# A change to a kernel

A Trainium2 kernel in raw Bass. Each change is traced through the code before it is run; then its result is given, and at the end why.

## The inputs

From the reference program:

~~~python
kernel_name = 'mk_adaln_ffn_d2_seqx_r4_989cb8'
~~~

The reference program's inputs, by name, type and shape:

~~~text
x: float32 [32, 64, 1024]
itok_B_8_3872: int32 [32]
itok_B_14_62: int32 [32]
L0_cond_log_dt: float32 [64]
L0_cond_C: float32 [64, 64, 2]
L0_cond_log_A_real: float32 [64, 64]
L0_cond_A_imag: float32 [64, 64]
L0_cond_D: float32 [64]
L0_ffn_qweight: int32 [8, 1024, 32]
L0_ffn_lut4: float32 [1024, 16]
L0_ffn_lut8: float32 [1024, 256]
L0_ffn_bias: float32 [1024]
L1_cond_W: float32 [1024, 1024]
L1_cond_b: float32 [1024]
L1_cond_lora_A: float32 [64, 1024, 16]
L1_cond_lora_B: float32 [64, 1024, 16]
L1_ffn_W: float32 [1024, 1024]
L1_ffn_b: float32 [1024]
L1_ffn_A: float32 [1024, 32]
L1_ffn_Bmat: float32 [32, 1024]
L1_ffn_LiMEs: float32 [8, 32]
~~~

## The kernel

This version passes the check below. Parts that the changes do not touch are left out, as marked.

~~~python
from contextlib import ExitStack
import numpy as np
import concourse.bass as bass
from concourse import mybir
F32 = mybir.dt.float32
BF16 = mybir.dt.bfloat16
F32R = mybir.dt.float32r
I32 = mybir.dt.int32
I16 = mybir.dt.int16
U8 = mybir.dt.uint8
ALU = mybir.AluOpType
ACT = mybir.ActivationFunctionType
AX = mybir.AxisListType
P = 128
B, H, L = 32, 64, 1024
T = B * H
KC = L // P
N = 64
NQ = H // 4
TC = 512
NCH = T // TC
R0, R1_, E = 16, 32, 8
BC = TC // H
EST_T = 64.0
LORA_SCALE = 2.0
DELTA_SCALE = 0.5
TWO_PI = 6.283185
MAGIC = 12582912.0
KPAD = P + L
A17 = 17
LW = 3 * A17 + 1
SPLITS = ((0, 3), (3, 6), (6, 8))
NPAIR = 4
# ... lines 34 to 50 left out
def build_kernel(nc, a, out):
    k_pad = nc.dram_tensor("k_pad", (H, KPAD), F32).ap()
    code_lo = nc.dram_tensor("code_lo", (L, L), U8).ap()
    lut_parts = nc.dram_tensor("lut_parts", (L, 16 * LW), BF16).ap()
    x1_store = nc.dram_tensor("x1_store", (NCH, P, KC, TC), F32).ap()
    high_rows = nc.dram_tensor("high_rows", (T,), U8).ap()
    ctx = ExitStack()
    with ctx:
        ctx.enter_context(nc.allow_non_contiguous_dma(reason="biases and the skip weights: a few KB, once"))
        def sb(name, shape, dt):
            return ctx.enter_context(nc.sbuf_tensor(name, shape, dt))
        def sem(name):
            return ctx.enter_context(nc.semaphore(name))
# ... lines 64 to 75 left out
        with ExitStack() as layer0:
            w01 = layer0.enter_context(nc.sbuf_tensor("w01", [P, 2 * KC * L], F32))
            w2 = layer0.enter_context(nc.sbuf_tensor("w2", [P, KC * L], F32))
        hi_lo = sb("hi_lo", [P, 2 * KC * L], F32R)
        w_low = sb("w_low", [P, KC * L], F32R)
        ps = ctx.enter_context(nc.psum_tensor("ps", [P, 8, 512], F32))
        ident = cst[:, C_ID:C_ID + P]
        def cc(at, n=1):
            at = at if at < C_LORA else at - 512
            return cst[:, at:at + n]
# ... lines 86 to 127 left out
        w1t = w2[:, :].rearrange("p (k o) -> p k o", k=KC)
        mid = act[:, :, 0:T]
        w_hi = hi_lo[:, 0:KC * L].rearrange("p (k o) -> p k o", k=KC)
        w_lo = w_low[:, :].rearrange("p (k o) -> p k o", k=KC)
# ... lines 132 to 148 left out
        zp = r3[0:R1_, 0:T]
        bm = r3[0:R1_, T:T + L]
        wt = u[0:E, L:2 * L]
        stage = [v[:, TC * i:TC * i + TC] for i in range(2)]
        rows_out = tail.rearrange("p (t two) l -> p t two l", two=2)
        cst_in = sem("cst_in"); ssm_in = sem("ssm_in"); q_loaded = sem("q_loaded"); lut_loaded = sem("lut_loaded")
        len_in = sem("len_in"); d_in = sem("d_in"); bias_in = sem("bias_in")
        held = sem("held")
        dve = sem("dve"); pool = sem("pool")
        act_id = sem("act_id"); act_dup = sem("act_dup"); act_ex = sem("act_ex"); act_big = sem("act_big")
        act_code = sem("act_code"); pool_pow = sem("pool_pow"); pool_parts = sem("pool_parts"); act_shift = sem("act_shift")
        act_lo = sem("act_lo"); code_t_ready = sem("code_t_ready")
        dve_lo = sem("dve_lo"); dve_ssm = sem("dve_ssm"); dve_k = sem("dve_k")
        pe_dup = sem("pe_dup"); pe_code = sem("pe_code"); pe_k = sem("pe_k")
        masks_ready = sem("masks_ready"); p_ready = sem("p_ready"); qc_ready = sem("qc_ready")
        k_stored = sem("k_stored"); lo_stored = sem("lo_stored"); parts_stored = sem("parts_stored")
        xq_in = sem("xq_in"); toe_hi_in = sem("toe_hi_in"); toe_lo_in = sem("toe_lo_in"); conv_hi = sem("conv_hi"); rep_in = [sem("rep_in0"), sem("rep_in1")]; lp_in = sem("lp_in")
        xm_done = sem("xm_done"); lb_done = sem("lb_done"); oh_done = sem("oh_done")
        px_full = sem("px_full"); px_free = sem("px_free"); conv_done = sem("conv_done"); ys_done = sem("ys_done")
        sq_done = sem("sq_done"); unit_done = sem("unit_done");
        mux = [sem("mux%d" % n) for n in range(4)]; mux_free = sem("mux_free"); bits_done = sem("bits_done")
        high_done = sem("high_done"); high_out = sem("high_out"); high_in = sem("high_in"); xr_in = sem("xr_in")
        l0_full = sem("l0_full"); l0_free = sem("l0_free"); l0_sel = sem("l0_sel"); l0_pick = sem("l0_pick"); xt_full = sem("xt_full")
        xres_full = sem("xres_full"); w1_in = sem("w1_in"); w1_full = sem("w1_full"); w1_free = sem("w1_free")
        x1_out = sem("x1_out"); x1_in = sem("x1_in"); x_used = sem("x_used"); w_split = sem("w_split")
        split_hi = sem("split_hi"); split_lo = sem("split_lo"); w_rounded = sem("w_rounded")
        ids_in = sem("ids_in"); aw_in = sem("aw_in"); lmask_in = sem("lmask_in"); la_in = sem("la_in"); lbn_in = sem("lbn_in")
        aw_full = sem("aw_full"); aw_done = sem("aw_done"); bt_full = sem("bt_full"); bt_done = sem("bt_done")
        in_full = sem("in_full"); in_done = sem("in_done"); c_full = sem("c_full"); c_free = sem("c_free")
        zh_full = sem("zh_full"); zh_done = sem("zh_done")
        g_full = sem("g_full"); g_dve = sem("g_dve"); g_act = sem("g_act"); w2_in = [sem("w2_in%d" % n) for n in range(5)]
        w2_full = sem("w2_full"); w2_free = sem("w2_free"); bm_in = sem("bm_in")
        f_full = sem("f_full"); f_free = sem("f_free"); st_used = sem("st_used"); row_free = sem("row_free")
        out_done = sem("out_done")
        block = ctx.enter_context(nc.Block())
        @block.sync
        def _(sp):
            sp.dma_start(cst[:, 0:P], a["cst"][:, 0:P]).then_inc(cst_in, 16)
            sp.dma_start(cst[:, P:C_END - 512], a["cst"][:, 640:C_END]).then_inc(cst_in, 16)
            for b in range(8):
                sp.dma_start(q_in[:, :, b, :], a["L0_ffn_qweight"][b].rearrange("(o p) w -> p o w", p=P)
                             ).then_inc(q_loaded, 16)
            sp.dma_start(ids[:, :], a["itok_B_14_62"].rearrange("(one b) -> one b", one=1)).then_inc(ids_in, 16)
            sp.dma_start(frow, a["feature_rows"].partition_broadcast(P)).then_inc(len_in, 16)
            for hh in range(4):
                sp.dma_start(lens_i[32 * hh:32 * hh + 32, :],
                             a["itok_B_8_3872"].rearrange("(b one) -> b one", one=1)).then_inc(len_in, 16)
            sp.dma_start(lut_in, a["L0_ffn_lut8"].rearrange("(o p) (a b) -> p o a b", p=P, a=16)).then_inc(lut_loaded, 16)
            sp.dma_start(lut4_in, a["L0_ffn_lut4"].rearrange("(o p) b -> p o b", p=P)).then_inc(lut_loaded, 16)
# ... lines 198 to 211 left out
            toe_src = bass.AP(k_pad.tensor, 1, [[4 * KPAD, NQ], [1, P], [KPAD, 4], [1, L]])
            with sp.Fori(0, NQ) as q:
                sp.wait_ge(xm_done, q + 1)
                for hh in range(4):
                    sp.dma_start(xq[32 * hh:32 * hh + 32], x_h[bass.ds(q * 4 + hh, 1)].rearrange("h b l -> (h b) l")
                                 ).then_inc(xq_in, 16)
                sp.wait_ge(lo_stored, 16)
                for half in range(2):
                    sp.wait_ge(oh_done, q * 4 + 2 * half + 2)
                    sp.sem_inc(held, 1)
                    for g in range(4):
                        sp.dma_start(rep[half][:, g // 2, (g % 2) * L:(g % 2 + 1) * L],
                                     lo_rep[bass.ds(q, 1), 4 * half + g]
                                     ).then_inc(rep_in[half], 16)
                sp.wait_ge(parts_stored, 16)
                sp.wait_ge(lb_done, q * 4 + 4)
                sp.sem_inc(held, 1)
                sp.dma_start(lp, lp_src[bass.ds(q, 1)]).then_inc(lp_in, 16)
                sp.wait_ge(k_stored, 80)
                for part, sem_in, used in ((1, toe_hi_in, conv_hi), (0, toe_lo_in, conv_done)):
                    sp.wait_ge(used, q + 1)
                    for hh in range(4):
                        sp.dma_start(toe[:, hh, 512 * part:512 * part + 512],
                                     toe_src[bass.ds(q, 1), :, hh, 512 * part:512 * part + 512]).then_inc(sem_in, 16)
            sp.wait_ge(high_done, 1)
            for hh in range(4):
# ... lines 238 to 243 left out
            x_rows = a["x"].rearrange("b h l -> (b h) l").rearrange("(c t p) l -> c p t l", c=NCH, p=P)
            with sp.Fori(0, NCH) as c:
                sp.wait_ge(xt_full, c * 8 + 8)
                sp.dma_start(xrow, x_rows[bass.ds(c, 1)]).then_inc(xr_in, 16)
                for s in range(2):
                    sp.wait_ge(w1_full, c * 4 + 2 * s + 2)
                    sp.dma_start(w_in, a["L1_cond_W"].rearrange("(n p) i -> n p i", p=P)[bass.ds(c * 2 + s, 1)]
                                 ).then_inc(w1_in, 16)
            sp.wait_ge(w1_full, 4 * NCH + 2)
            sp.wait_ge(ids_in, 16)
            lora_a = a["L1_cond_lora_A"].rearrange("n (k p) r -> n p k r", p=P)
            lora_b = a["L1_cond_lora_B"].rearrange("n (k p) r -> n p k r", p=P)
            with sp.Fori(0, NCH) as c:
                sp.wait_ge(l0_free, c * 8 + 10)
                sp.dma_start(x1_store[bass.ds(c, 1)].rearrange("c p k t -> (c p) k t"),
                             act[:, :, bass.ds(c * TC, TC)]).then_inc(x1_out, 16)
                sp.wait_ge(in_full, c + 1)
                who = []
                for n in range(BC):
                    who.append(sp.value_load(ids[0:1, bass.ds(c * BC + n, 1)], min_val=0, max_val=63))
                    sp.dma_start(la[:, :, R0 * n:R0 * n + R0], lora_a[bass.ds(who[n], 1)]).then_inc(la_in, 16)
                sp.wait_ge(xt_full, 8 * NCH + 8)
                sp.wait_ge(in_done, c + 1)
                sp.sem_inc(held, 1)
                sp.dma_start(lmask, a["cst"][:, C_LORA:C_LORA + TC]).then_inc(lmask_in, 16)
                sp.wait_ge(bt_full, c * 2 + 2)
                for n in range(BC):
                    sp.dma_start(lbn[:, :, R0 * n:R0 * n + R0], lora_b[bass.ds(who[n], 1)]).then_inc(lbn_in, 16)
            for n in range(KC):
                if n == 0:
                    sp.wait_ge(l0_free, 8 * NCH + 2)
                if n == 4:
                    sp.wait_ge(in_full, NCH + 1)
                if n >= 5:
                    sp.wait_ge(w2_full, 2 * n - 8)
                sp.dma_start(w_in2[n % 5], a["L1_ffn_W"][P * n:P * n + P, :].rearrange("p (b l) -> p b l", b=2)
                             ).then_inc(w2_in[n % 5], 16)
                if n == 4:
                    sp.wait_ge(c_full, 8 * NCH)
                    sp.wait_ge(zh_full, NCH)
                    sp.dma_start(bm, a["L1_ffn_Bmat"]).then_inc(bm_in, 16)
            o_rows = out.rearrange("b h l -> (b h) l").rearrange("(c t p) (two l) -> c p t two l", c=NCH, p=P, two=2)
            sp.wait_ge(x1_out, 16 * NCH)
            with sp.Fori(0, NCH) as c:
                sp.wait_ge(split_lo, c * 8 + 8 * NCH + 8)
                sp.dma_start(mid[:, :, bass.ds(c * TC, TC)], x1_store[bass.ds(c, 1)].rearrange("c p k t -> (c p) k t")
                             ).then_inc(x1_in, 16)
                sp.wait_ge(row_free, c * 8 + 12)
                for t in range(4):
                    sp.dma_start(o_rows[bass.ds(c, 1), :, t], rows_out[:, t]).then_inc(out_done, 16)
            sp.wait_ge(out_done, 64 * NCH + 64)
        @block.gpsimd
        def _(pl):
            pl.sem_inc(xm_done, 1)
            pl.sem_inc(lb_done, 4)
            pl.memset(zeros, 0.0).then_inc(pool, 1)
            pl.memset(d_col, 0.0).then_inc(pool, 1)
            pl.memset(small[:, 8:136], 1.0).then_inc(pool, 1)
            pl.memset(small[0:R1_, 3:4], 0.0).then_inc(pool, 1)
            pl.wait_ge(pool, 4)
            for hh in range(4):
                pl.dma_start(d_col[32 * hh:32 * hh + 1, :],
                             a["L0_cond_D"].rearrange("(q hh) -> hh q", hh=4)[hh:hh + 1, :]).then_inc(d_in, 16)
            def over(row, ramp):
                return sm[:, row].unsqueeze(2).broadcast_to([P, H, 32]), ramp.unsqueeze(1).broadcast_to([P, H, 32])
            pl.wait_ge(cst_in, 32)
            pl.wait_ge(dve_ssm, 1)
            pl.tensor_tensor(tp[0], *over(3, cc(C_R32, 32)), ALU.mult).then_inc(pool_pow, 1)
            pl.tensor_tensor(tp[1], *over(3, cc(C_R1, 32)), ALU.mult).then_inc(pool_pow, 1)
            pl.wait_ge(lut_loaded, 32)
            lut_t = lut_in.rearrange("p o a b -> p o b a")
            count = [4]
            def link(*instructions):
                for ins in instructions:
                    ins.then_inc(pool, 1)
                count[0] += len(instructions)
                pl.wait_ge(pool, count[0])
            link(pl.memset(parts[:, :, :, 3 * A17:LW], 0.0))
            for part in range(3):
                high_part, low_part = (parts[:, :, :, A17 * part:A17 * part + 16],
                                       parts[:, :, :, A17 * part + 16:A17 * part + 17])
                link(pl.tensor_copy(high_part, lut_t), pl.tensor_copy(low_part, lut4_in.unsqueeze(3)))
                if part < 2:
                    link(pl.tensor_tensor(lut_t, lut_t, high_part, ALU.subtract),
                         pl.tensor_tensor(lut4_in.unsqueeze(3), lut4_in.unsqueeze(3), low_part, ALU.subtract))
            pl.sem_inc(pool_parts, 1)
            pl.wait_ge(act_big, 5)
            pl.tensor_tensor(tp[4], tp[4], tp[1], ALU.mult).then_inc(qc_ready, 1)
            pl.wait_ge(masks_ready, 1)
            pl.wait_ge(aw_full, 1)
            with pl.Fori(0, NQ) as q:
                pl.wait_ge(xq_in, q * 64 + 64)
                pl.wait_ge(px_full, q * 4 + 2)
                pl.tensor_tensor(xm.rearrange("p (c l) -> p c l", c=KC),
                                 xq.rearrange("p (c l) -> p c l", c=KC)[:, :, ::-1],
                                 mask_rev.rearrange("p (c l) -> p c l", c=KC), ALU.mult).then_inc(xm_done, 1)
                pl.wait_ge(lp_in, q * 16 + 16)
                for pr in range(NPAIR):
                    pl.wait_ge(unit_done, q * 12 + 3 * pr + 3)
                    for g in range(2):
                        ins = pl.tensor_tensor(
                            lb[pr % 2][:, g],
                            lp[:, 2 * pr + g, 0:3 * A17].rearrange("p (s a) -> p s a", s=3).unsqueeze(2)
                            .broadcast_to([P, 3, 8, A17]),
                            cc(C_OWN, 8).unsqueeze(1).unsqueeze(3).broadcast_to([P, 3, 8, A17]), ALU.mult)
                    ins.then_inc(lb_done, 1)
        @block.scalar
        def _(ac):
# ... lines 352 to 410 left out
            def take(q, u):
                pr, j = u // 3, u % 3
                ac.wait_ge(mux[3], q * 12 + u + 2)
                first, end = SPLITS[j]
                src = ps[:, 2 + 2 * j:4 + 2 * j, 0:A17 * 8 * (end - first)].rearrange(
                    "p g (k o a) -> p g k o a", a=A17, o=8)
                for w, row in ((wh, 0), (wl, 16)):
                    ins = ac.activation(
                        w[:, first:end, bass.ds(q * 64 + 16 * pr, 16)].rearrange("p k (g o) -> p g k o", g=2),
                        src[:, :, :, :, row], ACT.Copy)
                ins.then_inc(mux_free, 1)
            def masked_rows(q):
                for k in range(2):
                    ac.wait_ge(px_full, q * 4 + k + 5)
                    ac.activation(ut[:, 4 * k:4 * k + 4], ps[:, k].rearrange("p (c t) -> p c t", c=4), ACT.Copy
                                  ).then_inc(px_free, 1)
            def quad(q, last):
                for u in range(9):
                    take(q, u)
                ac.wait_ge(ys_done, q + 2)
                ac.activation(junk, ys, ACT.Square, accum_out=ssq[:, bass.ds(q, 1)]).then_inc(sq_done, 1)
                take(q, 9)
                for k in range(2):
                    ac.wait_ge(px_full, q * 4 + k + 7)
                    dst = act[:, 4 * k:4 * k + 4, TC:TC + T].rearrange("p c (b h) -> p c b h", b=B)
                    ac.activation(dst[:, :, :, bass.ds(q * 4, 4)],
                                  ps[:, k].rearrange("p (c hh b) -> p c b hh", c=4, hh=4), ACT.Copy
                                  ).then_inc(px_free, 1)
                take(q, 10)
                if not last:
                    masked_rows(q + 1)
                take(q, 11)
# ... lines 443 to 447 left out
            masked_rows(0)
            with ac.Fori(0, NQ - 1) as q:
                quad(q, False)
            quad(NQ - 1, True)
            ac.wait_ge(mux[3], 12 * NQ + 1)
            ac.wait_ge(unit_done, 12 * NQ + 6)
            with ac.Fori(0, NCH) as c:
                for m in range(KC):
                    ac.wait_ge(xt_full, c * 8 + m + 9)
                    ac.wait_ge(l0_free, c * 8 + m + 1)
                    ac.activation(xres[m % 2], ps[:, 4 + m % 2, :], ACT.Copy).then_inc(xres_full, 1)
                    if m in (1, 5):
                        for b in range(2):
                            ac.wait_ge(w1_full, c * 4 + m // 2 + b + 3)
                            ac.activation(w1t[:, 4 * b:4 * b + 4, bass.ds(c * 256 + P * (m // 4), P)],
                                          ps[:, 6 + b].rearrange("p (k o) -> p k o", k=4), ACT.Copy
                                          ).then_inc(w1_free, 1)
            def split(chunk, seq):
                for k in range(KC):
                    ac.wait_ge(x_used, seq * 8 + k + 1)
                    ac.activation(x_hi[:, k], act[:, k, bass.ds(chunk * TC, TC)], ACT.Copy).then_inc(split_hi, 1)
            ac.wait_ge(l0_free, 8 * NCH + 2)
            split(0, 0)
            for m in range(KC):
                ac.activation(w_hi[:, :, P * m:P * m + P], w1t[:, :, P * m:P * m + P], ACT.Copy).then_inc(w_rounded, 1)
            def cond(c, last):
                for b in range(2):
                    ac.wait_ge(bt_full, c * 2 + b + 3)
                    ac.activation(lbt[:, TC * b:TC * b + TC], ps[:, 4 + b, :], ACT.Copy).then_inc(bt_done, 1)
                ac.wait_ge(x1_out, c * 16 + 16)
                for m in range(KC):
                    if m == KC - 1:
                        split(0 if last else c + 1, c + 1)
                    ac.wait_ge(c_full, c * 8 + m + 1)
                    ac.activation(mid[:, m, bass.ds(c * TC, TC)], ps[:, m % 4, :], ACT.Identity,
                                  bias=bias[:, KC + m:KC + m + 1]).then_inc(c_free, 1)
                ac.wait_ge(zh_full, c + 1)
                ac.activation(zh[:, bass.ds(c * TC, TC)], ps[0:R1_ + E, 7, :], ACT.Identity, bias=zbias
                              ).then_inc(zh_done, 1)
            with ac.Fori(0, NCH - 1) as c:
                cond(c, False)
            cond(NCH - 1, True)
            def w2_rows(n):
                for b in range(2):
                    ac.wait_ge(w2_full, 2 * n + b + 1)
                    ac.activation(w_hi[:, 4 * b:4 * b + 4, P * n:P * n + P],
                                  ps[:, 4 + 2 * (n % 2) + b].rearrange("p (k o) -> p k o", k=4), ACT.Copy
                                  ).then_inc(w_rounded, 1)
            for n in range(5):
                w2_rows(n)
            ac.wait_ge(g_dve, 11)
            ac.activation(gs[2], gs[1], ACT.Exp).then_inc(g_act, 1)
            for n in range(5, KC):
                w2_rows(n)
            ac.wait_ge(g_dve, 23)
            ac.activation(gs[4], gs[0], ACT.Exp, scale=-2.0).then_inc(g_act, 1)
            for b in range(2):
                ac.wait_ge(g_full, 4 + b)
                ac.activation(wt[:, TC * b:TC * b + TC], ps[0:E, 6 + b, :], ACT.Copy).then_inc(g_act, 1)
            def ffn(c, last):
                for m in range(KC):
                    if m == 6 and not last:
                        split(c + 1, c + NCH + 1)
                    ac.wait_ge(st_used, c * 8 + m + 3)
                    if m == 0:
                        ac.wait_ge(out_done, c * 64 + 64)
                    ac.activation(rows_out[:, :, m // 4, P * (m % 4):P * (m % 4) + P],
                                  ps[:, 4 + m % 4].rearrange("p (t o) -> p t o", t=4), ACT.Copy).then_inc(row_free, 1)
            with ac.Fori(0, NCH - 1) as c:
                ffn(c, False)
            ffn(NCH - 1, True)
        @block.tensor
        def _(pe):
            pe.sem_inc(conv_done, 1)
            pe.sem_inc(conv_hi, 1)
            pe.sem_inc(px_full, 4)
            pe.sem_inc(x_used, 8)
            pe.sem_inc(in_full, 1)
            pe.sem_inc(bt_full, 2)
            pe.sem_inc(unit_done, 6)
            pe.wait_ge(cst_in, 32)
            pe.wait_ge(act_dup, 4)
            for s in range(4):
                mm = pe.transpose(ps[:, 0, 64 * s:64 * s + 64], dup[:, s].rearrange("p d n -> p (d n)"),
# ... lines 532 to 548 left out
            for h in range(H):
                r = 32 * (h % 4)
                mm = pe.matmul(ps[r:r + 32, 1, 32 * (h // 4):32 * (h // 4) + 32], tp[2][:, h], tp[4][:, h],
                               start=(h < 4), stop=True, skip_group_check=True)
            mm.then_inc(pe_k, 1)
            def unit(q, u):
# ... lines 555 to 558 left out
                pe.wait_ge(mux_free, q * 12 + u + 1)
                first, end = SPLITS[j]
                for k in range(first, end):
                    at = A17 * 8 * (k - first)
                    for g in range(2):
                        for part in range(3):
                            mm = pe.matmul(ps[:, 2 + 2 * j + g, at:at + A17 * 8], oh[pr % 2][:, g, k * P:k * P + P],
                                           lb[pr % 2][:, g, part].rearrange("p o a -> p (o a)"), start=(part == 0),
                                           stop=(part == 2), skip_group_check=True)
                mm.then_inc(unit_done, 1)
            def transposes(src, q, batch):
                pe.wait_ge(px_free, q * 4 + batch + 1)
                for c in range(4):
                    k = 4 * (batch % 2) + c
                    mm = pe.transpose(ps[:, batch % 2, c * P:c * P + P], src[:, k * P:k * P + P], ident)
                mm.then_inc(px_full, 1)
            def convolve(bank, j):
                lo = max(512 * bank, P * j)
                for hh in range(4):
                    mm = pe.matmul(ps[32 * hh:32 * hh + 32, bank, lo - 512 * bank:512], ut[:, j, 32 * hh:32 * hh + 32],
                                   toe[:, hh, lo - P * j:512 * bank + 512 - P * j],
                                   start=(j == 0), stop=(j == 4 * bank + 3), skip_group_check=True)
                return mm
            after = {0: ((1, 0),), 1: ((1, 1),), 2: ((1, 2),), 3: ((1, 3),), 4: ((1, 4),), 5: ((1, 5),),
                     6: ((1, 6), (1, 7)), 7: ((0, 0), (0, 1)), 8: ((0, 2), (0, 3))}
            def quad(q, last):
                for u in range(3 * NPAIR):
# ... lines 586 to 597 left out
                    if u == 10:
                        pe.wait_ge(ys_done, q + 2)
                        transposes(ys, q, 2)
                        transposes(ys, q, 3)
                if not last:
                    pe.wait_ge(xm_done, q + 3)
                    transposes(xm, q + 1, 0)
# ... lines 605 to 609 left out
            transposes(xm, 0, 1)
            with pe.Fori(0, NQ - 1) as q:
                quad(q, False)
            quad(NQ - 1, True)
            pe.sem_inc(xt_full, 8)
            pe.sem_inc(w1_full, 2)
            pe.wait_ge(mux_free, 12 * NQ + 3)
            pe.wait_ge(px_free, 4 * NQ + 2)
            with pe.Fori(0, NCH) as c:
                for m in range(KC):
                    def products():
                        pe.wait_ge(l0_free, c * 8 + m + 1)
                        for bank, w in ((m % 2, wl), (2 + m % 2, wh)):
                            for k in range(KC):
                                mm = pe.matmul(ps[:, bank, :], w[:, k, P * m:P * m + P],
                                               act[:, k, bass.ds(c * TC + TC, TC)], start=(k == 0), stop=(k == KC - 1))
                        mm.then_inc(l0_full, 1)
                    def x_rows():
                        pe.wait_ge(xres_full, c * 8 + m + 1)
                        for t in range(4):
                            mm = pe.transpose(ps[:, 4 + m % 2, P * t:P * t + P], xrow[:, t, P * m:P * m + P], ident)
                        mm.then_inc(xt_full, 1)
# ... lines 632 to 647 left out
            def product(bank, m, seq, split_wait):
                for k in range(KC):
                    if m == 0:
                        split_wait(seq * 8 + k + 1)
                    for part, (w, x) in enumerate(((w_hi, x_hi), (w_hi, x_lo), (w_lo, x_hi))):
                        mm = pe.matmul(ps[:, bank, :], w[:, k, P * m:P * m + P], x[:, k], start=(k == 0 and part == 0),
                                       stop=False)
                    if m == KC - 1:
                        mm.then_inc(x_used, 1)
            with pe.Fori(0, NCH) as c:
                pe.wait_ge(l0_free, c * 8 + 10)
                pe.wait_ge(la_in, c * 128 + 128)
                pe.wait_ge(in_done, c + 1)
                for k in range(KC):
                    mm = pe.matmul(ps[:, 6, :], la[:, k], act[:, k, bass.ds(c * TC, TC)], start=(k == 0),
                                   stop=(k == KC - 1))
                mm.then_inc(in_full, 1)
# ... lines 665 to 671 left out
                for m in range(KC):
                    pe.wait_ge(c_free, c * 8 + m + 1)
                    pe.wait_ge(w_split, m + 1)
                    product(m % 4, m, c, lambda n: pe.wait_ge(split_lo, n))
                    if m == 0:
                        pe.wait_ge(bt_done, c * 2 + 4)
                        pe.wait_ge(in_done, c + 2)
                    pe.matmul(ps[:, m % 4, :], lbt[:, P * m:P * m + P], inter, start=False, stop=True
                              ).then_inc(c_full, 1)
                pe.wait_ge(zh_done, c + 1)
                for k in range(KC):
                    pe.wait_ge(c_free, c * 8 + k + 5)
                    pe.sem_inc(held, 1)
                    mm = pe.matmul(ps[0:R1_ + E, 7, :], aw[:, k, :], mid[:, k, bass.ds(c * TC, TC)], start=(k == 0),
                                   stop=(k == KC - 1))
                mm.then_inc(zh_full, 1)
            def w2_rows(n):
                pe.wait_ge(w2_in[n % 5], 16 * (n // 5) + 16)
                for b in range(2):
                    if n >= 2:
                        pe.wait_ge(w2_free, 2 * n + b - 3)
                    for k in range(4):
                        mm = pe.transpose(ps[:, 4 + 2 * (n % 2) + b, P * k:P * k + P],
                                          w_in2[n % 5][:, b, P * k:P * k + P], ident)
                    mm.then_inc(w2_full, 1)
            w2_rows(0)
            pe.wait_ge(zh_done, NCH + 1)
            anchors = zh.rearrange("r (n two) -> r n two", two=2)[:, :, 1]
            for g in range(8):
                pe.matmul(ps[:, 0, E * g:E * g + E], anchors[0:R1_, P * g:P * g + P], lim_sb[:, R1_:R1_ + E],
                          start=True, stop=True, skip_group_check=True)
            for g in range(8):
                mm = pe.matmul(ps[:, 3, E * g:E * g + E], anchors[R1_:R1_ + E, P * g:P * g + P],
                               cst[R1_:R1_ + E, R1_:R1_ + E], start=True, stop=True, skip_group_check=True)
            mm.then_inc(g_full, 1)
            w2_rows(1)
            pe.wait_ge(g_dve, 2)
            pe.transpose(ps[0:2, 1, 0:P], g1[0][:, 0:2], ident).then_inc(g_full, 1)
            w2_rows(2)
            pe.wait_ge(g_dve, 5)
            pe.matmul(ps[:, 2, 0:2], ones[0:2, :], g1[2][0:2, 0:2], start=True, stop=True).then_inc(g_full, 1)
            for n in range(3, KC):
                w2_rows(n)
            def weights(c, m):
                pe.wait_ge(f_free, c * 8 + m + 1)
                product(m % 4, m, c + NCH, lambda n: pe.wait_ge(split_lo, n))
            def experts(c, m):
                pe.matmul(ps[:, m % 4, :], bm[:, P * m:P * m + P], zp[:, bass.ds(c * TC, TC)], start=False,
                          stop=True).then_inc(f_full, 1)
            def rows(c, m):
                pe.wait_ge(f_free, c * 8 + m + 5)
                pe.wait_ge(row_free, c * 8 + m + 1)
                for t in range(4):
                    mm = pe.transpose(ps[:, 4 + m % 4, P * t:P * t + P], stage[m % 2][:, P * t:P * t + P], ident)
                mm.then_inc(st_used, 1)
            pe.sem_inc(st_used, 2)
            pe.wait_ge(w2_free, 16)
            pe.wait_ge(g_dve, 6)
            weights(0, 0)
            pe.wait_ge(g_dve, 30)
            for g in range(8):
                mm = pe.transpose(ps[0:E, 6 + g // 4, P * (g % 4):P * (g % 4) + P], gs[5][:, g], ident)
                if g % 4 == 3:
                    mm.then_inc(g_full, 1)
            weights(0, 1)
            pe.wait_ge(g_act, 4)
            for b in range(2):
                mm = pe.matmul(ps[0:R1_, 4 + b, :], lim_sb[0:E, 0:R1_], wt[:, TC * b:TC * b + TC], start=True, stop=True)
            mm.then_inc(g_full, 1)
            weights(0, 2)
            pe.wait_ge(bm_in, 16)
            pe.wait_ge(g_dve, 32)
            for m in range(3):
                experts(0, m)
            for m in range(3, KC):
                weights(0, m)
                if m == 3:
                    rows(0, 0)
                    rows(0, 1)
                else:
                    rows(0, m - 2)
                experts(0, m)
            rows(0, KC - 2)
            with pe.Fori(1, NCH) as c:
                for m in range(KC):
                    weights(c, m)
                    experts(c, m)
                    if m:
                        rows(c, m - 1)
                    else:
                        rows(c - 1, KC - 1)
            rows(NCH - 1, KC - 1)
        @block.vector
        def _(ve):
            count = [0]
            def link(ins):
                count[0] += 1
                ins.then_inc(dve, 1)
                ve.wait_ge(dve, count[0])
            ve.sem_inc(oh_done, 4)
            ve.sem_inc(f_free, 4)
            ve.sem_inc(ys_done, 1)
            ve.sem_inc(mux[3], 1)
# ... lines 775 to 782 left out
            def over(row, ramp):
                return sm[:, row].unsqueeze(2).broadcast_to([P, H, 32]), ramp.unsqueeze(1).broadcast_to([P, H, 32])
# ... lines 785 to 858 left out
            def quad(q, last):
# ... lines 860 to 868 left out
                def level(step, u):
                    pr, j = u // 3, u % 3
                    first, end = SPLITS[j]
                    w = (8, 4, 2, 1)[step]
                    rows = ps[:, 2 + 2 * j:4 + 2 * j, 0:A17 * 8 * (end - first)].rearrange(
                        "p g (ko a) -> p g ko a", a=A17)
                    if step:
                        ve.wait_ge(mux[step - 1], q * 12 + u + 1)
                    else:
                        ve.wait_ge(unit_done, q * 12 + u + 7)
                    ve.sem_inc(held, 1)
                    m = byte[:, 3 - step, 2 * pr:2 * pr + 2, 8 * first:8 * end]
                    ve.copy_predicated(rows[:, :, :, 0:w], m.unsqueeze(3).broadcast_to([P, 2, 8 * (end - first), w]),
                                       rows[:, :, :, w:2 * w]).then_inc(mux[step], 1)
                for u in range(3 * NPAIR):
# ... lines 884 to 887 left out
                    if u:
                        level(3, u - 1)
                    if u % 3 == 2 and (u < 6 or not last):
                        pr = u // 3
                        nxt = (pr + 2) % 4
# ... lines 893 to 902 left out
                level(3, u)
            with ve.Fori(0, NQ - 1) as q:
                quad(q, False)
            quad(NQ - 1, True)
            ve.wait_ge(sq_done, NQ + 1)
            ve.tensor_scalar(high[:, :], ssq[:, :], EST_T * EST_T, None, ALU.is_gt).then_inc(high_done, 1)
            ve.sem_inc(l0_free, 2)
            ve.wait_ge(high_in, 16)
            with ve.Fori(0, NCH) as c:
                ve.wait_ge(l0_free, c * 8 + 2)
                ve.tensor_copy(high_now, high_all[:, bass.ds(c * TC, TC)]).then_inc(l0_pick, 1)
                for m in range(KC):
                    if m == 0:
                        ve.wait_ge(l0_pick, c + 1)
                    ve.wait_ge(l0_full, c * 8 + m + 1)
                    ve.sem_inc(held, 1)
                    ve.copy_predicated(ps[:, m % 2, :], high_now, ps[:, 2 + m % 2, :]).then_inc(l0_sel, 1)
                    ve.wait_ge(l0_sel, c * 8 + m + 1)
                    ve.wait_ge(xres_full, c * 8 + m + 3)
                    ve.scalar_tensor_tensor(act[:, m, bass.ds(c * TC, TC)], ps[:, m % 2, :], bias[:, m:m + 1],
                                            xres[m % 2], ALU.add, ALU.add).then_inc(l0_free, 1)
            ve.sem_inc(in_done, 1)
            def split(chunk, seq):
                for k in range(KC):
                    ve.wait_ge(split_hi, seq * 8 + k + 1)
                    ve.tensor_tensor(x_lo[:, k], act[:, k, bass.ds(chunk * TC, TC)], x_hi[:, k].bitcast(F32),
                                     ALU.subtract).then_inc(split_lo, 1)
            def projections(c):
                ve.wait_ge(in_full, c + 2)
                ve.wait_ge(lmask_in, c * 16 + 16)
                ve.tensor_tensor(inter, ps[:, 6, :], lmask, ALU.mult).then_inc(in_done, 1)
            split(0, 0)
            for m in range(KC):
                ve.wait_ge(w_rounded, m + 1)
                block_m = w1t[:, :, P * m:P * m + P]
                ve.tensor_tensor(w_lo[:, :, P * m:P * m + P], block_m, w_hi[:, :, P * m:P * m + P].bitcast(F32),
                                 ALU.subtract).then_inc(w_split, 1)
                if m == 1:
                    projections(0)
            split(1, 1)
            with ve.Fori(1, NCH - 1) as c:
                projections(c)
                split(c + 1, c + 1)
            projections(NCH - 1)
            split(0, NCH)
            def w2_rows(n):
                for b in range(2):
                    ve.wait_ge(w_rounded, KC + 2 * n + b + 1)
                    at = (slice(None), slice(4 * b, 4 * b + 4), slice(P * n, P * n + P))
                    ve.tensor_tensor(w_lo[at], ps[:, 4 + 2 * (n % 2) + b].rearrange("p (k o) -> p k o", k=4),
                                     w_hi[at].bitcast(F32), ALU.subtract).then_inc(w2_free, 1)
            def step(ins):
                gate[0] += 1
                ins.then_inc(g_dve, 1)
                ve.wait_ge(g_dve, gate[0])
            gate = [0]
            wide = lambda x: x.unsqueeze(2).broadcast_to([P, 8, E])
            w2_rows(0)
            ve.wait_ge(g_full, 1)
            step(ve.tensor_copy(gt.rearrange("p s g e -> p s (g e)"), ps[:, 0:4:3, 0:64]))
            step(ve.tensor_reduce(g1[0][:, 0:2], gt, AX.XY, ALU.max, apply_absolute_value=True))
            w2_rows(1)
            ve.wait_ge(g_full, 2)
            step(ve.tensor_reduce(g1[1][0:2, 0:1], ps[0:2, 1, 0:P], AX.X, ALU.max))
            step(ve.tensor_scalar(g1[1][0:2, 1:2], g1[1][0:2, 0:1], 1e-6, None, ALU.max))
            step(ve.tensor_scalar(g1[2][0:2, 0:2], cst[0:2, 0:2], g1[1][0:2, 1:2], None, ALU.mult))
            w2_rows(2)
            ve.wait_ge(g_full, 3)
            step(ve.reciprocal(g1[3][:, 0:2], ps[:, 2, 0:2]))
            step(ve.tensor_scalar(g1[3][:, 2:4], g1[3][:, 0:2], 0.5, None, ALU.mult))
            step(ve.tensor_scalar(gs[0], gt[:, 0], g1[3][:, 2:3], None, ALU.mult))
            step(ve.scalar_tensor_tensor(gs[0], gt[:, 1], g1[3][:, 3:4], gs[0], ALU.mult, ALU.add))
            step(ve.tensor_reduce(g1[4], gs[0], AX.X, ALU.max))
            step(ve.tensor_tensor(gs[1], gs[0], wide(g1[4]), ALU.subtract))
            w2_rows(3)
            w2_rows(4)
            ve.wait_ge(g_act, 1)
            step(ve.tensor_reduce(g1[5], gs[2], AX.X, ALU.add))
            step(ve.reciprocal(g1[6], g1[5]))
            step(ve.tensor_tensor(gs[1], gs[2], wide(g1[6]), ALU.mult))
            for g in range(8):
                step(ve.max(gs[3][:, g], gs[1][:, g]))
            step(ve.tensor_tensor(gs[0], gs[1], wide(gs[3][:, :, 1]), ALU.subtract))
            for n in range(5, KC):
                w2_rows(n)
            ve.wait_ge(g_act, 2)
            step(ve.tensor_scalar(gs[4], gs[4], 1.0, None, ALU.add))
            step(ve.reciprocal(gs[4], gs[4]))
            step(ve.tensor_tensor(gs[2], gs[1], gs[4], ALU.mult))
            step(ve.tensor_reduce(g1[7], gs[2], AX.X, ALU.add))
            step(ve.tensor_scalar(g1[8], g1[7], 1e-9, None, ALU.add))
            step(ve.reciprocal(g1[9], g1[8]))
            step(ve.tensor_tensor(gs[5], gs[2], wide(g1[9]), ALU.mult))
            ve.wait_ge(g_full, 6)
            for b in range(2):
                step(ve.scalar_tensor_tensor(
                    zp[:, 2 * TC * b:2 * TC * b + 2 * TC].rearrange("r (n two) -> r n two", two=2),
                    zh[0:R1_, 2 * TC * b:2 * TC * b + 2 * TC].rearrange("r (n two) -> r n two", two=2), DELTA_SCALE,
                    ps[0:R1_, 4 + b, :].unsqueeze(2).broadcast_to([R1_, TC, 2]), ALU.mult, ALU.mult))
            def ffn(c, last):
                ve.wait_ge(x1_in, c * 16 + 16)
                for m in range(KC):
                    ve.wait_ge(f_full, c * 8 + m + 1)
                    ve.wait_ge(st_used, c * 8 + m + 1)
                    ve.scalar_tensor_tensor(stage[m % 2], ps[:, m % 4, :], bias[:, 2 * KC + m:2 * KC + m + 1],
                                            mid[:, m, bass.ds(c * TC, TC)], ALU.add, ALU.add).then_inc(f_free, 1)
                    if m == 6 and not last:
                        split(c + 1, c + NCH + 1)
            with ve.Fori(0, NCH - 1) as c:
                ffn(c, False)
            ffn(NCH - 1, True)
_INPUTS = ["x", "itok_B_8_3872", "itok_B_14_62", "L0_cond_log_dt", "L0_cond_C", "L0_cond_log_A_real", "L0_cond_A_imag",
           "L0_cond_D", "L0_ffn_qweight", "L0_ffn_lut4", "L0_ffn_lut8", "L0_ffn_bias", "L1_cond_W", "L1_cond_b",
           "L1_cond_lora_A", "L1_cond_lora_B", "L1_ffn_W", "L1_ffn_b", "L1_ffn_A", "L1_ffn_Bmat", "L1_ffn_LiMEs"]
def kernel(**inputs):
    import concourse.bacc as bacc
    from concourse.bass_utils import run_bass_kernel_spmd
    nc = bacc.Bacc("TRN2", target_bir_lowering=False, num_devices=1)
    arrays = {name: np.ascontiguousarray(inputs[name]) for name in _INPUTS}
    arrays["cst"], arrays["feature_rows"] = shape_constants()
    aps = {name: nc.dram_tensor("in_" + name, x.shape, mybir.dt.from_np(x.dtype), kind="ExternalInput").ap()
           for name, x in arrays.items()}
    out = nc.dram_tensor("out_rows", (B, H, L), F32, kind="ExternalOutput").ap()
    build_kernel(nc, aps, out)
    result = run_bass_kernel_spmd(nc, [{"in_" + name: x for name, x in arrays.items()}], core_ids=[0])
    return result.results[0]["out_rows"]
~~~

## The check

Each version is built for the chip and then run in the instruction-level simulator with its race detector on. The run must end, and the outputs must be finite and agree with the reference within bounds. A version can fail by a data race, a semaphore race, a deadlock, NaN or inf, wrong values, a read of memory that it has not written, or a refusal by the build. The simulator fills memory that was never written with NaN and refuses most reads of bytes that still belong to an earlier tile.

## Change 1, to the kernel above

~~~diff
--- before.py
+++ after.py
@@ -170,7 +170,7 @@
         high_done = sem("high_done"); high_out = sem("high_out"); high_in = sem("high_in"); xr_in = sem("xr_in")
         l0_full = sem("l0_full"); l0_free = sem("l0_free"); l0_sel = sem("l0_sel"); l0_pick = sem("l0_pick"); xt_full = sem("xt_full")
         xres_full = sem("xres_full"); w1_in = sem("w1_in"); w1_full = sem("w1_full"); w1_free = sem("w1_free")
-        x1_out = sem("x1_out"); x1_in = sem("x1_in"); x_used = sem("x_used"); w_split = sem("w_split")
+        x1_out = sem("x1_out"); x1_in = [sem("x1_in%d" % k) for k in range(KC)]; x_used = sem("x_used"); w_split = sem("w_split")
         split_hi = sem("split_hi"); split_lo = sem("split_lo"); w_rounded = sem("w_rounded")
         ids_in = sem("ids_in"); aw_in = sem("aw_in"); lmask_in = sem("lmask_in"); la_in = sem("la_in"); lbn_in = sem("lbn_in")
         aw_full = sem("aw_full"); aw_done = sem("aw_done"); bt_full = sem("bt_full"); bt_done = sem("bt_done")
@@ -283,14 +283,22 @@
                     sp.wait_ge(zh_full, NCH)
                     sp.dma_start(bm, a["L1_ffn_Bmat"]).then_inc(bm_in, 16)
             o_rows = out.rearrange("b h l -> (b h) l").rearrange("(c t p) (two l) -> c p t two l", c=NCH, p=P, two=2)
-            sp.wait_ge(x1_out, 16 * NCH)
-            with sp.Fori(0, NCH) as c:
-                sp.wait_ge(split_lo, c * 8 + 8 * NCH + 8)
-                sp.dma_start(mid[:, :, bass.ds(c * TC, TC)], x1_store[bass.ds(c, 1)].rearrange("c p k t -> (c p) k t")
-                             ).then_inc(x1_in, 16)
+            def residual(c):
+                for k in range(KC):
+                    sp.wait_ge(split_lo, c * 8 + 8 * NCH + k + 1)
+                    sp.sem_inc(held, 1)
+                    sp.dma_start(mid[:, k, bass.ds(c * TC, TC)],
+                                 x1_store[bass.ds(c, 1), :, k].rearrange("c p t -> (c p) t")).then_inc(x1_in[k], 16)
+            def results(c):
                 sp.wait_ge(row_free, c * 8 + 12)
                 for t in range(4):
                     sp.dma_start(o_rows[bass.ds(c, 1), :, t], rows_out[:, t]).then_inc(out_done, 16)
+            sp.wait_ge(x1_out, 16 * NCH)
+            residual(0)
+            with sp.Fori(0, NCH - 1) as c:
+                residual(c + 1)
+                results(c)
+            results(NCH - 1)
             sp.wait_ge(out_done, 64 * NCH + 64)
         @block.gpsimd
         def _(pl):
@@ -497,13 +505,14 @@
                 w2_rows(n)
             ac.wait_ge(g_dve, 11)
             ac.activation(gs[2], gs[1], ACT.Exp).then_inc(g_act, 1)
-            for n in range(5, KC):
-                w2_rows(n)
+            w2_rows(5)
             ac.wait_ge(g_dve, 23)
             ac.activation(gs[4], gs[0], ACT.Exp, scale=-2.0).then_inc(g_act, 1)
             for b in range(2):
                 ac.wait_ge(g_full, 4 + b)
                 ac.activation(wt[:, TC * b:TC * b + TC], ps[0:E, 6 + b, :], ACT.Copy).then_inc(g_act, 1)
+            w2_rows(6)
+            w2_rows(7)
             def ffn(c, last):
                 for m in range(KC):
                     if m == 6 and not last:
@@ -710,7 +719,7 @@
             w2_rows(2)
             pe.wait_ge(g_dve, 5)
             pe.matmul(ps[:, 2, 0:2], ones[0:2, :], g1[2][0:2, 0:2], start=True, stop=True).then_inc(g_full, 1)
-            for n in range(3, KC):
+            for n in range(3, 6):
                 w2_rows(n)
             def weights(c, m):
                 pe.wait_ge(f_free, c * 8 + m + 1)
@@ -725,24 +734,29 @@
                     mm = pe.transpose(ps[:, 4 + m % 4, P * t:P * t + P], stage[m % 2][:, P * t:P * t + P], ident)
                 mm.then_inc(st_used, 1)
             pe.sem_inc(st_used, 2)
-            pe.wait_ge(w2_free, 16)
             pe.wait_ge(g_dve, 6)
+            pe.wait_ge(w2_free, 2)
             weights(0, 0)
+            pe.wait_ge(w2_free, 12)
             pe.wait_ge(g_dve, 30)
             for g in range(8):
                 mm = pe.transpose(ps[0:E, 6 + g // 4, P * (g % 4):P * (g % 4) + P], gs[5][:, g], ident)
                 if g % 4 == 3:
                     mm.then_inc(g_full, 1)
+            w2_rows(6)
             weights(0, 1)
+            pe.wait_ge(w2_free, 14)
             pe.wait_ge(g_act, 4)
             for b in range(2):
                 mm = pe.matmul(ps[0:R1_, 4 + b, :], lim_sb[0:E, 0:R1_], wt[:, TC * b:TC * b + TC], start=True, stop=True)
             mm.then_inc(g_full, 1)
+            w2_rows(7)
             weights(0, 2)
             pe.wait_ge(bm_in, 16)
             pe.wait_ge(g_dve, 32)
             for m in range(3):
                 experts(0, m)
+            pe.wait_ge(w2_free, 16)
             for m in range(3, KC):
                 weights(0, m)
                 if m == 3:
@@ -983,8 +997,7 @@
             for g in range(8):
                 step(ve.max(gs[3][:, g], gs[1][:, g]))
             step(ve.tensor_tensor(gs[0], gs[1], wide(gs[3][:, :, 1]), ALU.subtract))
-            for n in range(5, KC):
-                w2_rows(n)
+            w2_rows(5)
             ve.wait_ge(g_act, 2)
             step(ve.tensor_scalar(gs[4], gs[4], 1.0, None, ALU.add))
             step(ve.reciprocal(gs[4], gs[4]))
@@ -993,17 +1006,19 @@
             step(ve.tensor_scalar(g1[8], g1[7], 1e-9, None, ALU.add))
             step(ve.reciprocal(g1[9], g1[8]))
             step(ve.tensor_tensor(gs[5], gs[2], wide(g1[9]), ALU.mult))
+            w2_rows(6)
             ve.wait_ge(g_full, 6)
             for b in range(2):
                 step(ve.scalar_tensor_tensor(
                     zp[:, 2 * TC * b:2 * TC * b + 2 * TC].rearrange("r (n two) -> r n two", two=2),
                     zh[0:R1_, 2 * TC * b:2 * TC * b + 2 * TC].rearrange("r (n two) -> r n two", two=2), DELTA_SCALE,
                     ps[0:R1_, 4 + b, :].unsqueeze(2).broadcast_to([R1_, TC, 2]), ALU.mult, ALU.mult))
+            w2_rows(7)
             def ffn(c, last):
-                ve.wait_ge(x1_in, c * 16 + 16)
                 for m in range(KC):
                     ve.wait_ge(f_full, c * 8 + m + 1)
                     ve.wait_ge(st_used, c * 8 + m + 1)
+                    ve.wait_ge(x1_in[m], c * 16 + 16)
                     ve.scalar_tensor_tensor(stage[m % 2], ps[:, m % 4, :], bias[:, 2 * KC + m:2 * KC + m + 1],
                                             mid[:, m, bass.ds(c * TC, TC)], ALU.add, ALU.add).then_inc(f_free, 1)
                     if m == 6 and not last:
~~~

### Trace

1. The hunks, in order:
   - Semaphores: `x1_in` becomes eight, one per `k`.
   - SP: the whole-chunk load of `mid` becomes `residual(c)`, eight loads from `x1_store`. `results(c)` holds the output DMAs. The order becomes residual(0), then {residual(c+1), results(c)}, then results(3).
   - ACT: `w2_rows(6)` and `(7)` move behind the two `wt` copies.
   - PE: rows 6 and 7 move between the first `weights` calls. The single `w2_free` 16 becomes 2, 12, 14 and 16. Banks 4-7 are touched.
   - DVE: rows 5 stays before `g_act` 2, rows 6 follows the step that writes `gs[5]`, and rows 7 follows the `zp` steps.
   - DVE `ffn`: one `x1_in` wait per chunk becomes one per `m`.

2. Builder items. `x1_store[bass.ds(c, 1), :, k]` has shape (1, 128, 512) and rearranges to (128, 512). That matches `mid[:, k, bass.ds(c * TC, TC)]`, fp32 on both sides, with partitions in dim 0. An SP copy from DRAM to SBUF is legal.

3. Which columns does `weights(0, 0)` need? `product` reads `w[:, k, P*m:P*m+P]`, and `w2_rows(n)` fills columns `P*n` for all eight k. So m needs only rows n = m, whose last increment makes `w2_free` 2m+2. For m=0 the new wait 2 suffices. m=1 and m=2 come after 12 (4 and 6 needed). m=3 to 7 come after 16. ACT's high part precedes DVE's low part through `w_rounded`, so `w2_free` covers both.

4. Result banks of those products. Bank 0 was read by step 1, bank 1 by step 3, bank 2 by step 6 (`g1[3][:, 0:2]`). `pe.wait_ge(g_dve, 6)` precedes `weights(0, 0)`. `f_free` starts at 4, so m=0..3 pass.

5. Counting `g_dve`: 6 is the reciprocal, 11 the subtract into `gs[1]`, 14 the multiply, 22 the last max, 23 the subtract into `gs[0]`, 30 `gs[5]`, 31 and 32 `zp`. The constants 11, 23, 30 and 32 agree. The moved calls use no `step`.

6. Banks 6 and 7. Rows 5 uses them; DVE releases them at `w2_free` 12, which PE now waits for before the `gs[5]` transposes. ACT copies them after `g_full` 4 and 5, making `g_act` 4. PE passes `g_act` 4 before rows 7 overwrites them. Rows 7 itself asks for 11 and 12, already met. `rows(0, 2)` reuses bank 6 after `w2_free` 16.

7. Banks 4 and 5. Rows 4 releases them at 9 and 10, exactly what rows 6 waits for (2*6+b-3). Rows 6 releases them at 14, and PE waits for 14 before the `lim_sb` product. DVE reads them in steps 31 and 32. `rows(0, 0)` and `rows(0, 1)` reuse them after `g_dve` 32. No bank in the moved part has two unordered users.

8. Does the moved part form a cycle?
   - PE rows 5 needs `w2_free` 7 and 8, from DVE rows 3, which precedes DVE's `g_act` 1 wait. ACT rows 3 precedes its `g_dve` 11 wait.
   - DVE rows 5 needs `w_rounded` 19 and 20, which ACT gives before waiting for 23, already reached. ACT then gives `g_act` 2 and DVE reaches 30.
   - PE transposes, ACT copies, PE transposes rows 6 without needing ACT's progress, ACT rounds to 22, DVE subtracts to 14.
   - PE gives `g_full` 6 and transposes rows 7; DVE does steps 31 and 32; ACT gives 23 and 24; DVE gives 16. The chain runs forward.

9. Weight input slots. Row 6 sits in slot 1, requested after `w2_full` 4; row 7 in slot 2, after 6. PE waits for 32 on each. These slots now live while `wt`, `gs[5]` and `zp` are written. The definitions of `w_in2` and `gs` are in lines 132 to 148, left out, so an overlap cannot be excluded or shown.

10. The residual overwrite. Chunk 0, k=0 loads at `split_lo` 33, k=7 at 40. Each value follows DVE's read of `act[:, k, 0:512]`, and through `split_hi` ACT's read. PE's `aw` product over chunk 0 finished earlier: ACT passed `zh_full` 1 in cond(0), before its split of sequence 4. Chunk 3 waits for 57 to 64, produced in ffn(2). `sp.wait_ge(x1_out, 16 * NCH)` orders the DRAM reads after the stores.

11. SP order. residual(1) needs `split_lo` 41..48, made in ffn(0) at m=6. ACT's split there needs `x_used` from `weights(0, 7)`, which precedes `rows(0, 5)` on PE. results(0) then needs `row_free` 12, produced by ffn(0). ffn(1) needs `out_done` 128, issued before SP blocks in residual(2). The last trip is results(3), after residual(3). There is no cycle.

12. Can two loads share `x1_in[k]` in flight? For k=0..6, DVE has waited for 16 before its split at m=6, so load (1,k) follows. For k=7 it has not: the split gives `split_lo` 48, SP may issue load (1,7), and only then does DVE reach `ve.wait_ge(x1_in[7], 16)`. The Trainium skill's DMA page says completion is not FIFO per issuing engine, so two loads sharing one semaphore can fill a count between them. On paper load (0,7) is not ordered before load (1,7)'s increments.

13. How strictly is that treated? `x1_out` looks alike on SP's side in unchanged lines: iteration 0 stores with increment 16, then passes `in_full` 1, `in_done` 1 and `bt_full` 2, none of which implies ACT's `x1_out` 16. Iteration 1 stores again on the same semaphore, and ACT then waits for 16. That version passes. It weighs against a report for two DMAs of one SP queue, but does not prove its absence. Load (0,7) is issued before almost all of ffn(0), so its data should be there at m=7. For c=1 and c=2 the pattern repeats with 32 and 48; the last chunk has no following load.

14. The other new waits. `ve.wait_ge(x1_in[m], c * 16 + 16)` matches one load per chunk and per k, four in all, the last being 64. The wait precedes the read of `mid[:, m, ...]`, so no residual is read before its wait.

15. Forecast. Bank reuse, counts and order of the moved weight rows all close. The riskiest access is the m=7 read of `mid`, closed only by `ve.wait_ge(x1_in[7], c * 16 + 16)`, whose semaphore may already carry the next chunk's increments. A semaphore race there is the chief danger, with hidden overlap of `w_in2` second. As the accepted `x1_out` pattern looks alike on SP's side, a pass is somewhat more likely.

Verdict before the run: it passes the check (chance of passing: 60 in 100).

### Result

The version failed with a semaphore race.

~~~text
SemaphoreRace: SP (I-621) increments semaphore 175:x1_in7 from 16 to 32 and is not ordered after DVE (I-5363)'s wait for it >= 16, which can be met by SP (I-492) (incremented it to 16) and also by this update: on hardware the wait may pass after either.
~~~

## Trying a fix

Step 12 found this fault. SP (I-621) is load (1,7), taking `x1_in7` from 16 to 32; I-492 is load (0,7), and DVE (I-5363) waits for 16 at m=7. DVE must make that wait before its split at m=6 releases SP.

~~~diff
--- before.py
+++ after.py
@@ -1023,4 +1023,5 @@
                                             mid[:, m, bass.ds(c * TC, TC)], ALU.add, ALU.add).then_inc(f_free, 1)
                     if m == 6 and not last:
+                        ve.wait_ge(x1_in[7], c * 16 + 16)
                         split(c + 1, c + NCH + 1)
             with ve.Fori(0, NCH - 1) as c:
~~~

The split's `split_lo` increments now follow DVE's wait on `x1_in[7]`, so the next load follows both that wait and the increments it counted. The later wait at m=7 counts the same increments and is safe too. Load (c,7) was released in the previous chunk's split, or by `split(0, NCH)`, so no cycle arises. The other seven semaphores were already ordered. An overlap of `w_in2` in left-out lines remains the main risk. Chance of passing: 82 in 100.

The patched version passed the check.

The pass confirms that the added wait closes the reported race and that nothing later fails the check; the patched version was not run on a chip. The patch cures the fault. It gives up an overlap: all eight parts of DVE's split now wait for load (c,7). "DVE must make that wait" is too strong, since SP could wait for `x1_in[7]` itself.

## Why change 1 failed

A wait for at least a count is safe from an increment ordered after that wait, or after the increments that it counted. The message applies that rule, and the Trainium skill's DMA page gives the reason: two DMAs in flight on one semaphore can fill a count early. A chip could thus read stale `mid`, though load (0,7) is issued much earlier (not run). Before the change, `sp.wait_ge(row_free, c * 8 + 12)` likely gave the order; the starting value of `row_free` is in lines left out.

The trace in hindsight. Step 12 found the fault exactly: "For k=7 it has not: the split gives `split_lo` 48, SP may issue load (1,7)". Step 13 then went wrong with "It weighs against a report for two DMAs of one SP queue". It assumed, unchecked, that a pass of `x1_out` shows what the checker tolerates for another semaphore. It also let "its data should be there at m=7" stand for an order, though the DMA page cited in step 12 gives one queue no completion order.

The printed lines do leave `x1_out` without such an order; neither the message nor the printed code explains why it was not reported. Step 15 carried the error into a 60 for passing. Step 9's doubt about `w_in2` concerns lines that the patched version leaves unchanged, and that version passes.

To carry over. When a later DMA on a semaphore can be issued before the consumer has waited for the present count, as with a prefetched load in parts, check for every semaphore whether the next increment is ordered after the consumer's wait for the present count, or after the increments which that wait counts: either order is enough, and without one the wait may be reported, as here. An unreported similar pattern elsewhere does not close that check.
